# A change to a kernel

A Trainium2 kernel in Tile for eight cores. Each change is traced through the code before it is run; then its result is given, and at the end why.

## The inputs

From the reference program:

~~~python
kernel_name = 'mk_seq_postln_d1_jaxref_r8_44db34'
~~~

The reference program's inputs, by name, type and shape, before any split over the cores:

~~~text
L0_attn_hidden_states: bfloat16 [2, 1024, 512]
L0_attn_up_w: bfloat16 [128, 512]
L0_attn_gate_w: bfloat16 [128, 512]
L0_attn_local_point: bfloat16 [128]
L0_attn_local_approx_output: bfloat16 [512, 128]
L0_attn_fuse_weight: bfloat16 [512, 128, 6]
L0_attn_discount_factor: bfloat16 [6]
L0_attn_ffn_gate_w: bfloat16 [1248, 512]
L0_attn_ffn_up_w: bfloat16 [1248, 512]
L0_attn_ffn_down_w: bfloat16 [512, 1248]
L0_ffn_c1_w: bfloat16 [16, 512]
L0_ffn_c2_w: bfloat16 [1792, 16]
L0_ffn_w1: bfloat16 [1792, 512]
L0_ffn_w2t: bfloat16 [1792, 512]
~~~

## The kernel

This version passes the check below.

~~~python
import concourse.bass as bass
from concourse import mybir
from concourse.masks import make_identity
from concourse.replica_groups import get_dma_mask_from_physical, logical_to_physical_core_id
from concourse.libnrt import PhysicalAddress
BF = mybir.dt.bfloat16
F32 = mybir.dt.float32
ACT = mybir.ActivationFunctionType
OP = mybir.AluOpType
AX = mybir.AxisListType
ENG = mybir.EngineType
def input_shard_spec():
    return {"L0_attn_hidden_states": (None, ("core_a", "core_b", "hbm"), None)}
def kernel(tc, ins, outs):
    nc = tc.nc
    out = outs[0]
    H, S, F, G, I = 512, 128, 1248, 6, 1792
    NB = 14
    CH = NB * 32
    hs = ins["L0_attn_hidden_states"]
    gw, uw, lp = ins["L0_attn_gate_w"], ins["L0_attn_up_w"], ins["L0_attn_local_point"]
    lao, fuse, disc = ins["L0_attn_local_approx_output"], ins["L0_attn_fuse_weight"], ins["L0_attn_discount_factor"]
    fg, fu, fd = ins["L0_attn_ffn_gate_w"], ins["L0_attn_ffn_up_w"], ins["L0_attn_ffn_down_w"]
    c1, c2, w1, w2 = ins["L0_ffn_c1_w"], ins["L0_ffn_c2_w"], ins["L0_ffn_w1"], ins["L0_ffn_w2t"]
    with (
        tc.sbuf_pool(name="const", bufs=1) as cp,
        tc.sbuf_pool(name="work", bufs=3) as wp,
        tc.sbuf_pool(name="small", bufs=4) as sp,
        tc.psum_pool(name="acc", bufs=2) as accp,
        tc.psum_pool(name="mm", bufs=2) as mmp,
        tc.psum_pool(name="pi", bufs=2) as pip,
        tc.psum_pool(name="tp", bufs=2) as tpp,
        tc.manual_schedule(engines={ENG.PE, ENG.SP, ENG.DVE, ENG.Activation}),
    ):
        def ct(shape, name, dt=BF):
            return cp.tile(shape, dt, name=name)
        xT = ct([128, 4, 256], "xT")
        gwn, uwn = ct([128, H], "gwn"), ct([128, H], "uwn")
        gwT, uwT = ct([128, 4, S], "gwT"), ct([128, 4, S], "uwT")
        laoT = ct([128, H], "laoT")
        fgT, fuT = ct([128, 4, F], "fgT"), ct([128, 4, F], "fuT")
        fdT = ct([128, 10, H], "fdT")
        c1n, c1T = ct([16, H], "c1n"), ct([128, 4, 16], "c1T")
        c2n, c2x, c2T = ct([32, 56 * 16], "c2n"), ct([32, 56, 32], "c2x"), ct([32, I], "c2T")
        w1T, w2n = ct([128, 4, I], "w1T"), ct([128, 14, H], "w2n")
        fun, fuT6 = ct([128, 4, S, G], "fun"), ct([128, G, H], "fuT6")
        lpb, dcb = ct([128, 1], "lpb"), ct([128, G], "dcb")
        ident, wz = ct([128, 128], "ident"), ct([128, 512], "wz")
        T, L = nc.sync.dma_start_transpose, nc.sync.dma_start
        nc.vector.memset(wz[:], 0.0)
        T(out=xT[:], in_=hs[:, :, :].rearrange("b t h -> (b t) h"))
        nc.scalar.dma_start(out=gwn[:], in_=gw[:, :])
        nc.scalar.dma_start(out=uwn[:], in_=uw[:, :])
        nc.gpsimd.dma_start(out=lpb[:], in_=lp.rearrange("(p o) -> p o", o=1))
        nc.gpsimd.dma_start(out=dcb[:], in_=disc[:].unsqueeze(0).to_broadcast([128, G]))
        make_identity(nc, ident[:])
        fuv = fuse.rearrange("(j p) s g -> p j s g", p=128)
        FP = ((0, 256), (256, 512), (512, 768), (768, 1024), (1024, F))
        for i, (f0, f1) in enumerate(FP):
            T(out=fgT[:, :, f0:f1], in_=fg[f0:f1, :])
            T(out=fuT[:, :, f0:f1], in_=fu[f0:f1, :])
            if i < 4:
                L(out=fun[:, i], in_=fuv[:, i])
            if i == 1:
                L(out=c2n[:], in_=c2.rearrange("(p j) r -> p (j r)", p=32))
                L(out=c1n[:], in_=c1[:, :])
        T(out=laoT[:], in_=lao[:, :])
        T(out=fdT[:, 0:4, :], in_=fd[:, 0:512])
        T(out=fdT[:, 4:9, :], in_=fd[:, 512:1152])
        T(out=fdT[:, 9, :], in_=fd[:, F - 128:F])
        w2v = w2.rearrange("(j p) d -> p j d", p=128)
        for c in range(4):
            T(out=w1T[:, :, c * CH:(c + 1) * CH], in_=w1[c * CH:(c + 1) * CH, :])
        L(out=w2n[:, 0:7, :], in_=w2v[:, 0:7, :])
        L(out=w2n[:, 7:14, :], in_=w2v[:, 7:14, :])
        base, nd, e6 = ct([128, G], "base", F32), ct([128, G], "nd", F32), ct([128, G], "e6", F32)
        nc.gpsimd.memset(base[:], 2.718281828459045)
        nc.gpsimd.tensor_scalar(out=nd[:], in0=dcb[:], scalar1=-1.0, scalar2=None, op0=OP.mult)
        nc.gpsimd.tensor_tensor(out=e6[:], in0=base[:], in1=nd[:], op=OP.pow)
        lpf, eps = ct([128, 1], "lpf", F32), ct([128, 1], "eps", F32)
        nc.vector.tensor_copy(out=lpf[:], in_=lpb[:])
        nc.vector.memset(eps[:], 1e-5)
        nc.gpsimd.memset(c2x[:], 0.0)
        def mm(o, l, r, start=True, stop=True):
            nc.tensor.matmul(o, lhsT=l, rhs=r, start=start, stop=stop)
        def ptile():
            return tpp.tile([128, 768], BF, name="pt", tag="tp")
        def mtile(name, pool=mmp):
            return pool.tile([128, 512], F32, name=name, tag="t")
        def transpose4(dst, src, np_, w, eng):
            pt = ptile()
            for j in range(4):
                nc.tensor.transpose(pt[0:w, j * np_:(j + 1) * np_], src(j), ident[0:np_, 0:np_])
            eng(out=dst, in_=pt[0:w, 0:4 * np_])
        vcopy, acopy = nc.vector.tensor_copy, nc.scalar.copy
        pw = mtile("pw")
        for _ in range(7):
            mm(pw[:], wz[:, 0:128], wz[:])
        transpose4(gwT[:].rearrange("p j s -> p (j s)"), lambda j: gwn[:, j * 128:(j + 1) * 128], 128, 128, vcopy)
        transpose4(uwT[:].rearrange("p j s -> p (j s)"), lambda j: uwn[:, j * 128:(j + 1) * 128], 128, 128, vcopy)
        tm = ct([128, 7, 256], "tm")
        ps = pip.tile([128, 2, 256], F32, name="ps", tag="t")
        for i, w in enumerate((gwT, uwT)):
            for k in range(4):
                mm(ps[:, i, :], w[:, k, :], xT[:, k, :], k == 0, k == 3)
        d, d2, dk = ct([128, 256], "d", F32), ct([128, 256], "d2", F32), ct([128, 256], "dk", F32)
        nc.vector.tensor_scalar(out=d[:], in0=ps[:, 0, :], scalar1=lpf[:], scalar2=None, op0=OP.subtract)
        prev = ct([128, 256], "q0", F32)
        nc.vector.tensor_tensor(out=prev[:], in0=ps[:, 1, :], in1=d[:], op=OP.mult)
        acopy(out=tm[:, 6, :], in_=ps[:, 1, :])
        def powers():
            q = prev
            nc.vector.tensor_tensor(out=d2[:], in0=d[:], in1=d[:], op=OP.mult)
            nc.vector.scalar_tensor_tensor(out=dk[:], in0=d2[:], scalar=6.25, in1=d[:], op0=OP.is_le, op1=OP.mult)
            for m in range(G):
                if m:
                    qn = ct([128, 256], f"q{m}", F32)
                    nc.vector.tensor_tensor(out=qn[:], in0=q[:], in1=(dk if m == 4 else d)[:], op=OP.mult)
                    q = qn
                nc.scalar.activation(out=tm[:, m, :], in_=q[:], func=ACT.Copy, scale=e6[:, m:m + 1])
        act = ct([128, 10, 256], "act")
        def ffn_up(f):
            f0 = f * 128 if f < 9 else F - 128
            pf = (mmp, pip)[f % 2].tile([128, 2, 256], F32, name="pf", tag="t")
            for i, w in enumerate((fgT, fuT)):
                for k in range(4):
                    mm(pf[:, i, :], w[:, k, f0:f0 + 128], xT[:, k, :], k == 0, k == 3)
            sg = wp.tile([128, 256], F32, name="sg")
            nc.scalar.activation(out=sg[:], in_=pf[:, 0, :], func=ACT.Silu)
            nc.vector.tensor_tensor(out=act[:, f, :], in0=sg[:], in1=pf[:, 1, :], op=OP.mult)
            if f == 9:
                nc.vector.memset(act[0:32, 9, :], 0.0)
        def fuse_t(j):
            pt = ptile()
            for g in range(G):
                nc.tensor.transpose(pt[:, g * 128:(g + 1) * 128], fun[:, j, :, g], ident[:])
            (acopy if j % 2 else vcopy)(out=fuT6[:, :, j * 128:(j + 1) * 128], in_=pt[:].rearrange("p (g h) -> p g h", g=G))
        for i in range(5):
            ffn_up(2 * i)
            if i == 0:
                powers()
            ffn_up(2 * i + 1)
            if i < 4:
                fuse_t(i)
            if i == 2:
                nc.vector.tensor_copy(out=c2x[:, :, 0:16], in_=c2n[:].rearrange("p (j r) -> p j r", r=16))
            if i == 3:
                nc.vector.transpose(out=c2T[:].rearrange("r (p j) -> r j p", p=32), in_=c2x[:])
        warm = sp.tile([128, 1], F32, name="warm")
        nc.scalar.activation(out=warm[:], in_=eps[:], func=ACT.Sqrt)
        transpose4(c1T[:].rearrange("p j r -> p (j r)"), lambda j: c1n[:, j * 128:(j + 1) * 128], 16, 128, vcopy)
        accs = [accp.tile([128, 512], F32, name="acc", tag="acc") for _ in range(2)]
        def s_part(t):
            acc, tok = accs[t], slice(t * 128, (t + 1) * 128)
            mm(acc[:], tm[:, 6, tok], laoT[:], True, False)
            for k in range(4):
                mm(acc[:, k * 128:(k + 1) * 128], xT[:, k, tok], ident[:], False, False)
            for m in range(G):
                mm(acc[:], tm[:, m, tok], fuT6[:, m, :], False, False)
        def down(t, f0, f1):
            acc, tok = accs[t], slice(t * 128, (t + 1) * 128)
            for f in range(f0, f1):
                mm(acc[:], act[:, f, tok], fdT[:, f, :], False, f == 9)
        def layernorm(acc, dst):
            st, mv = sp.tile([128, 6], F32, name="st"), sp.tile([128, 2], F32, name="mv")
            nc.vector.bn_stats(out=st[:], in_=acc[:])
            nc.vector.bn_aggr(out=mv[:], in_=st[:])
            sd, rs = sp.tile([128, 1], F32, name="sd"), sp.tile([128, 1], F32, name="rs")
            nc.scalar.activation(out=sd[:], in_=mv[:, 1:2], func=ACT.Sqrt, bias=eps[:])
            nc.vector.reciprocal(out=rs[:], in_=sd[:])
            nc.vector.tensor_scalar(out=dst, in0=acc[:], scalar1=mv[:, 0:1], scalar2=rs[:], op0=OP.subtract, op1=OP.mult)
        xls = [ct([128, H], f"xl{t}") for t in range(2)]
        xlTs = [ct([128, 4, 128], f"xlT{t}") for t in range(2)]
        zs = [ct([16, 128], f"z{t}") for t in range(2)]
        def xl_t(t):
            transpose4(xlTs[t][:].rearrange("p k t -> p (k t)"), lambda k: xls[t][:, k * 128:(k + 1) * 128], 128, 128, acopy)
        def zmm(t):
            pz = mtile("pz", pip)
            for k in range(4):
                mm(pz[0:16, 0:128], c1T[:, k, :], xlTs[t][:, k, :], k == 0, k == 3)
            acopy(out=zs[t][:], in_=pz[0:16, 0:128])
        hms = [ct([128, I], f"hm{t}") for t in range(2)]
        hmTs = [ct([128, 14, 128], f"hmT{t}") for t in range(2)]
        hrs = [ct([128, I], f"hr{t}") for t in range(2)]
        def ph(t, c):
            cs = slice(c * CH, (c + 1) * CH)
            p = mtile("ph")
            for k in range(4):
                mm(p[:, 0:CH], xlTs[t][:, k, :], w1T[:, k, cs], k == 0, k == 3)
            nc.scalar.activation(out=hrs[t][:, cs], in_=p[:, 0:CH], func=ACT.Relu)
        def pi(t, c):
            cs = slice(c * CH, (c + 1) * CH)
            p = mtile("pi", pip)
            mm(p[:, 0:CH], zs[t][:], c2T[0:16, cs])
            bm = sp.tile([128, NB], F32, name="bm")
            pv = p[:, 0:CH].rearrange("p (b i) -> p b i", i=32)
            nc.vector.tensor_reduce(out=bm[:], in_=pv, axis=AX.X, op=OP.max)
            mk = wp.tile([128, CH], BF, name="mk")
            nc.vector.tensor_tensor(out=mk[:].rearrange("p (b i) -> p b i", i=32), in0=pv,
                                    in1=bm[:].unsqueeze(2).to_broadcast([128, NB, 32]), op=OP.is_ge)
            return mk
        def mask(t, c, mk):
            cs = slice(c * CH, (c + 1) * CH)
            nc.vector.tensor_tensor(out=hms[t][:, cs], in0=hrs[t][:, cs], in1=mk[:], op=OP.mult)
        accs2 = []
        def hm_t(t, j0, j1):
            pt = ptile()
            for j in range(j0, j1):
                nc.tensor.transpose(pt[:, (j - j0) * 128:(j - j0 + 1) * 128], hms[t][:, j * 128:(j + 1) * 128], ident[:])
            acopy(out=hmTs[t][:, j0:j1, :].rearrange("p j t -> p (j t)"), in_=pt[:, 0:(j1 - j0) * 128])
        def down2(t, j0, j1):
            acc = accs2[t]
            for j in range(j0, j1):
                mm(acc[:], hmTs[t][:, j, :], w2n[:, j, :], j == 0, j == 13)
                if j == 0:
                    for k in range(4):
                        mm(acc[:, k * 128:(k + 1) * 128], xlTs[t][:, k, :], ident[:], False, False)
        SEG = ((0, 3), (3, 7), (7, 10), (10, 14))
        s_part(0)
        down(0, 0, 10)
        layernorm(accs[0], xls[0][:])
        s_part(1)
        down(1, 0, 3)
        xl_t(0)
        down(1, 3, 5)
        zmm(0)
        down(1, 5, 7)
        mk = pi(0, 0)
        down(1, 7, 10)
        layernorm(accs[1], xls[1][:])
        ph(0, 0)
        mask(0, 0, mk)
        every = [ct([128, 8, H], f"every{t}") for t in range(2)]
        for t in range(2):
            nc.vector.tensor_copy(out=every[t][:, 0, 0:1], in_=hms[0][:, 0:1])
        ph(0, 1)
        mask(0, 1, pi(0, 1))
        ph(0, 2)
        mask(0, 2, pi(0, 2))
        ph(0, 3)
        xl_t(1)
        mask(0, 3, pi(0, 3))
        zmm(1)
        ph(1, 0)
        ph(1, 1)
        mask(1, 0, pi(1, 0))
        accs2.append(accp.tile([128, 512], F32, name="acc2", tag="acc"))
        accs2.append(accp.tile([128, 512], F32, name="acc2", tag="acc"))
        hm_t(0, *SEG[0])
        hm_t(0, *SEG[1])
        down2(0, *SEG[0])
        ph(1, 2)
        mask(1, 1, pi(1, 1))
        hm_t(0, *SEG[2])
        down2(0, *SEG[1])
        ph(1, 3)
        mask(1, 2, pi(1, 2))
        hm_t(0, *SEG[3])
        down2(0, *SEG[2])
        mask(1, 3, pi(1, 3))
        hm_t(1, *SEG[0])
        down2(0, *SEG[3])
        ys = ct([128, 2, H], "ys")
        layernorm(accs2[0], ys[:, 0, :])
        hm_t(1, *SEG[1])
        down2(1, *SEG[0])
        hm_t(1, *SEG[2])
        down2(1, *SEG[1])
        hm_t(1, *SEG[3])
        down2(1, *SEG[2])
        down2(1, *SEG[3])
        layernorm(accs2[1], ys[:, 1, :])
        with tc.collective(replica_groups=[list(range(8))], shared_outs=[e[:] for e in every], sems=2) as cc:
            for t in range(2):
                ov = out[t, :, :].rearrange("(r p) d -> p r d", p=128)
                for arm in tc.SwitchCoreId([ENG.Pool, ENG.SP], n=128):
                    rank = arm.logical % 8
                    first = arm.logical - rank
                    dst = logical_to_physical_core_id(first)
                    masks = [get_dma_mask_from_physical(logical_to_physical_core_id(first + r), dst) for r in range(1, 8)]
                    if rank == 0:
                        nc.sync.dma_start(out=ov[:, 0, :], in_=ys[:, t, :])
                        if t == 0:
                            cc.wait_entry_barrier(synchronizes=[every[t][:]])
                        cc.wait_inc(cc.sems[t], sum(m.bit_count() for m in masks), acquire=[every[t][:]])
                        nc.sync.dma_start(out=ov[:, 1:8, :], in_=every[t][:, 1:8, :])
                    else:
                        pa = PhysicalAddress.from_phys(dst, node_id=arm.node_id_4)
                        assert pa.rid == arm.pa.rid
                        cc.remote_dma(every[t][:, rank, :], ys[:, t, :], remote_sem=cc.sems[t], pid=pa.pnc,
                                      routing_id=pa.rid, dma_engine_mask=masks[rank - 1])
~~~

## The check

Each version is built for the chip and then run in the instruction-level simulator with its race detector on. The run must end, and the outputs must be finite and agree with the reference within bounds. A version can fail by a data race, a semaphore race, a deadlock, NaN or inf, wrong values, a read of memory that it has not written, or a refusal by the build. The simulator fills memory that was never written with NaN and refuses most reads of bytes that still belong to an earlier tile. Tile gives a tile its slot at its first write; tiles of one tag take their slots in the order in which the code first writes them, while other ready work may be reordered; a deadlock over slots is found when the kernel is built.

## Change 1, to the kernel above

~~~diff
--- before.py
+++ after.py
@@ -80,6 +80,8 @@
         lpf, eps = ct([128, 1], "lpf", F32), ct([128, 1], "eps", F32)
         nc.vector.tensor_copy(out=lpf[:], in_=lpb[:])
         nc.vector.memset(eps[:], 1e-5)
+        warm = [sp.tile([128, 1], F32, name="warm") for _ in range(2)]
+        nc.scalar.activation(out=warm[0][:], in_=eps[:], func=ACT.Silu)
         nc.gpsimd.memset(c2x[:], 0.0)
         def mm(o, l, r, start=True, stop=True):
             nc.tensor.matmul(o, lhsT=l, rhs=r, start=start, stop=stop)
@@ -108,16 +110,15 @@
         prev = ct([128, 256], "q0", F32)
         nc.vector.tensor_tensor(out=prev[:], in0=ps[:, 1, :], in1=d[:], op=OP.mult)
         acopy(out=tm[:, 6, :], in_=ps[:, 1, :])
-        def powers():
-            q = prev
-            nc.vector.tensor_tensor(out=d2[:], in0=d[:], in1=d[:], op=OP.mult)
-            nc.vector.scalar_tensor_tensor(out=dk[:], in0=d2[:], scalar=6.25, in1=d[:], op0=OP.is_le, op1=OP.mult)
-            for m in range(G):
-                if m:
-                    qn = ct([128, 256], f"q{m}", F32)
-                    nc.vector.tensor_tensor(out=qn[:], in0=q[:], in1=(dk if m == 4 else d)[:], op=OP.mult)
-                    q = qn
-                nc.scalar.activation(out=tm[:, m, :], in_=q[:], func=ACT.Copy, scale=e6[:, m:m + 1])
+        qs = [prev]
+        def power(m):
+            if m == 0:
+                nc.vector.tensor_tensor(out=d2[:], in0=d[:], in1=d[:], op=OP.mult)
+                nc.vector.scalar_tensor_tensor(out=dk[:], in0=d2[:], scalar=6.25, in1=d[:], op0=OP.is_le, op1=OP.mult)
+            else:
+                qs.append(ct([128, 256], f"q{m}", F32))
+                nc.vector.tensor_tensor(out=qs[m][:], in0=qs[m - 1][:], in1=(dk if m == 4 else d)[:], op=OP.mult)
+            nc.scalar.activation(out=tm[:, m, :], in_=qs[m][:], func=ACT.Copy, scale=e6[:, m:m + 1])
         act = ct([128, 10, 256], "act")
         def ffn_up(f):
             f0 = f * 128 if f < 9 else F - 128
@@ -137,17 +138,18 @@
             (acopy if j % 2 else vcopy)(out=fuT6[:, :, j * 128:(j + 1) * 128], in_=pt[:].rearrange("p (g h) -> p g h", g=G))
         for i in range(5):
             ffn_up(2 * i)
-            if i == 0:
-                powers()
+            if i < 3:
+                power(2 * i)
             ffn_up(2 * i + 1)
+            if i < 3:
+                power(2 * i + 1)
             if i < 4:
                 fuse_t(i)
             if i == 2:
                 nc.vector.tensor_copy(out=c2x[:, :, 0:16], in_=c2n[:].rearrange("p (j r) -> p j r", r=16))
             if i == 3:
                 nc.vector.transpose(out=c2T[:].rearrange("r (p j) -> r j p", p=32), in_=c2x[:])
-        warm = sp.tile([128, 1], F32, name="warm")
-        nc.scalar.activation(out=warm[:], in_=eps[:], func=ACT.Sqrt)
+        nc.scalar.activation(out=warm[1][:], in_=eps[:], func=ACT.Sqrt)
         transpose4(c1T[:].rearrange("p j r -> p (j r)"), lambda j: c1n[:, j * 128:(j + 1) * 128], 16, 128, vcopy)
         accs = [accp.tile([128, 512], F32, name="acc", tag="acc") for _ in range(2)]
         def s_part(t):
@@ -161,21 +163,27 @@
             acc, tok = accs[t], slice(t * 128, (t + 1) * 128)
             for f in range(f0, f1):
                 mm(acc[:], act[:, f, tok], fdT[:, f, :], False, f == 9)
-        def layernorm(acc, dst):
-            st, mv = sp.tile([128, 6], F32, name="st"), sp.tile([128, 2], F32, name="mv")
-            nc.vector.bn_stats(out=st[:], in_=acc[:])
-            nc.vector.bn_aggr(out=mv[:], in_=st[:])
-            sd, rs = sp.tile([128, 1], F32, name="sd"), sp.tile([128, 1], F32, name="rs")
+        def layernorm(acc, dst, stats=None, split=0):
+            mv = sp.tile([128, 2], F32, name="mv")
+            if stats is None:
+                stats = sp.tile([128, 1, 6], F32, name="st")
+                nc.vector.bn_stats(out=stats[:, 0, :], in_=acc[:])
+            nc.vector.bn_aggr(out=mv[:], in_=stats[:])
+            sd, rs, nm = (sp.tile([128, 1], F32, name=n) for n in ("sd", "rs", "nm"))
             nc.scalar.activation(out=sd[:], in_=mv[:, 1:2], func=ACT.Sqrt, bias=eps[:])
             nc.vector.reciprocal(out=rs[:], in_=sd[:])
-            nc.vector.tensor_scalar(out=dst, in0=acc[:], scalar1=mv[:, 0:1], scalar2=rs[:], op0=OP.subtract, op1=OP.mult)
+            nc.vector.tensor_scalar(out=nm[:], in0=mv[:, 0:1], scalar1=rs[:], scalar2=-1.0, op0=OP.mult, op1=OP.mult)
+            if split:
+                nc.vector.tensor_scalar(out=dst[:, 0:split], in0=acc[:, 0:split], scalar1=mv[:, 0:1], scalar2=rs[:],
+                                        op0=OP.subtract, op1=OP.mult)
+            nc.scalar.activation(out=dst[:, split:], in_=acc[:, split:], func=ACT.Identity, scale=rs[:], bias=nm[:])
         xls = [ct([128, H], f"xl{t}") for t in range(2)]
         xlTs = [ct([128, 4, 128], f"xlT{t}") for t in range(2)]
         zs = [ct([16, 128], f"z{t}") for t in range(2)]
         def xl_t(t):
             transpose4(xlTs[t][:].rearrange("p k t -> p (k t)"), lambda k: xls[t][:, k * 128:(k + 1) * 128], 128, 128, acopy)
         def zmm(t):
-            pz = mtile("pz", pip)
+            pz = mtile("pz")
             for k in range(4):
                 mm(pz[0:16, 0:128], c1T[:, k, :], xlTs[t][:, k, :], k == 0, k == 3)
             acopy(out=zs[t][:], in_=pz[0:16, 0:128])
@@ -218,16 +226,16 @@
         SEG = ((0, 3), (3, 7), (7, 10), (10, 14))
         s_part(0)
         down(0, 0, 10)
-        layernorm(accs[0], xls[0][:])
+        layernorm(accs[0], xls[0])
         s_part(1)
-        down(1, 0, 3)
+        down(1, 0, 2)
         xl_t(0)
-        down(1, 3, 5)
+        down(1, 2, 5)
         zmm(0)
-        down(1, 5, 7)
+        down(1, 5, 8)
         mk = pi(0, 0)
-        down(1, 7, 10)
-        layernorm(accs[1], xls[1][:])
+        down(1, 8, 10)
+        layernorm(accs[1], xls[1])
         ph(0, 0)
         mask(0, 0, mk)
         every = [ct([128, 8, H], f"every{t}") for t in range(2)]
@@ -236,29 +244,29 @@
         ph(0, 1)
         mask(0, 1, pi(0, 1))
         ph(0, 2)
+        xl_t(1)
         mask(0, 2, pi(0, 2))
         ph(0, 3)
-        xl_t(1)
+        zmm(1)
         mask(0, 3, pi(0, 3))
-        zmm(1)
         ph(1, 0)
-        ph(1, 1)
         mask(1, 0, pi(1, 0))
         accs2.append(accp.tile([128, 512], F32, name="acc2", tag="acc"))
         accs2.append(accp.tile([128, 512], F32, name="acc2", tag="acc"))
         hm_t(0, *SEG[0])
         hm_t(0, *SEG[1])
+        ph(1, 1)
+        mask(1, 1, pi(1, 1))
         down2(0, *SEG[0])
-        ph(1, 2)
-        mask(1, 1, pi(1, 1))
         hm_t(0, *SEG[2])
         down2(0, *SEG[1])
-        ph(1, 3)
         mask(1, 2, pi(1, 2))
         hm_t(0, *SEG[3])
+        ph(1, 2)
         down2(0, *SEG[2])
         mask(1, 3, pi(1, 3))
         hm_t(1, *SEG[0])
+        ph(1, 3)
         down2(0, *SEG[3])
         ys = ct([128, 2, H], "ys")
         layernorm(accs2[0], ys[:, 0, :])
@@ -268,8 +276,13 @@
         down2(1, *SEG[1])
         hm_t(1, *SEG[3])
         down2(1, *SEG[2])
-        down2(1, *SEG[3])
-        layernorm(accs2[1], ys[:, 1, :])
+        st2 = sp.tile([128, 2, 6], F32, name="st2")
+        for h in range(2):
+            hc = slice(h * 256, (h + 1) * 256)
+            for j in range(*SEG[3]):
+                mm(accs2[1][:, hc], hmTs[1][:, j, :], w2n[:, j, hc], False, j == 13)
+            nc.vector.bn_stats(out=st2[:, h, :], in_=accs2[1][:, hc])
+        layernorm(accs2[1], ys[:, 1, :], st2, 256)
         with tc.collective(replica_groups=[list(range(8))], shared_outs=[e[:] for e in every], sems=2) as cc:
             for t in range(2):
                 ov = out[t, :, :].rearrange("(r p) d -> p r d", p=128)
~~~

### Trace

1. The hunks, in diff order.
 - Warm-up: two `warm` tiles from `sp` (tag `warm`, 4 slots); a Silu on `warm[0]` reads `eps`.
 - `powers()` becomes `power(m)`, spread over three trips; touches `d2`, `dk`, `q1`..`q5`, `tm[:, 0..5, :]`.
 - The late `warm` becomes `warm[1]`.
 - `layernorm` gains `stats` and `split`, tile `nm`, and a ScalarE Identity for the final scale.
 - `zmm` takes `pz` from `mmp` instead of `pip`.
 - `down(1, ...)` is cut at 2, 5, 8, and the layernorm calls pass tiles.
 - `xl_t(1)`, `zmm(1)`, and the `ph(1, c)` / `mask(1, c, ...)` calls are reordered.
 - The last `down2(1, *SEG[3])` is split into two column halves, with `st2` and a `bn_stats` per half.

2. Warm-up. `nc.vector.memset(eps[:], 1e-5)` precedes the Silu in the code, so Tile orders ScalarE after VectorE. Both tiles fit within 4 slots, and nothing reads them. `warm[1]` is first written after `warm[0]`, in code order. Closed.

3. Powers. Does every `qs[m - 1]` exist when used? Trip i=0 runs `power(0)` and `power(1)`; i=1 runs 2 and 3; i=2 runs 4 and 5. `power(0)` writes `d2` and then `dk`. `power(1)` appends `q1` and multiplies `qs[0]` (`prev`) by `d`. `power(4)` uses `dk`, already written. All six slices `tm[:, 0..5, :]` are written before `s_part(0)`, and `tm[:, 6, :]` by the earlier `acopy`. The arithmetic matches the removed loop. Closed.

4. Layernorm. `stats[:, 0, :]` is a [128, 6] write and `bn_aggr` reads [128, 1, 6], the same six values. `nm = mean * rs * -1`, and Identity gives `rs*x + nm = (x - mean)*rs`. The Trainium skill's ScalarE page gives `func(scale * in + bias)` with per-partition [128,1] operands, so the form is legal. With `split=0`, `dst[:, 0:]` covers all 512 columns; with 256, VectorE writes 0:256 and ScalarE 256:512. Both engines read one PSUM bank, which would collide unordered, but Tile serializes any same-bank pair of engines within a tensor. Closed by that dependency.

5. `pz` in `mmp`. Two slots of tag `t`, shared with `ph` and `pf`. For `zmm(0)` the earlier users are the last even `pf` tiles, evacuated by the `sg` activation and the `act` multiply. For `zmm(1)` the earlier ones are `ph(0, 2)` and `ph(0, 3)`, each released by its Relu. Is there a cycle? `ph(0, 3)` precedes `zmm(1)` on PE and its Relu precedes the `pz` copy on ScalarE; none of these waits on a later instruction. Closed.

6. Token-0 order. `down(1, 0, 2)`, `(2, 5)`, `(5, 8)`, `(8, 10)` still cover 0..9 once, with f == 9 last. `pi(0, 0)` follows `zmm(0)`; `ph(0, 0)` precedes `mask(0, 0, mk)`; likewise 1, 2 and 3: `ph(0, 3)`, `zmm(1)`, `mask(0, 3, ...)`. `xl_t(1)` follows `layernorm(accs[1], xls[1])`. Closed.

7. Token-1 order, with the reordered calls written out: `ph(1, 0)`, `mask(1, 0)`, `hm_t(0)` for two segments, `ph(1, 1)`, `mask(1, 1)`, `down2(0, SEG[0])`, `hm_t(0, SEG[2])`, `down2(0, SEG[1])`, `mask(1, 2)`, `hm_t(0, SEG[3])`, `ph(1, 2)`, `down2(0, SEG[2])`, `mask(1, 3)`, `hm_t(1, SEG[0])`, `ph(1, 3)`. Does each mask come after its Relu? The writer is `out=hrs[t][:, cs]` in `ph`; the reader is `in0=hrs[t][:, cs]` in `mask`.
 - c=0: columns 0:448, written by `ph(1, 0)`, then read. Good.
 - c=1: columns 448:896, written by `ph(1, 1)`, then read. Good.
 - c=2: columns 896:1344 are read by `mask(1, 2, pi(1, 2))`, while `ph(1, 2)` comes after it and after `hm_t(0, *SEG[3])`. Not written yet.
 - c=3: columns 1344:1792 are read by `mask(1, 3, ...)`, with `ph(1, 3)` after `hm_t(1, *SEG[0])`. Not written yet.

8. Could another line fill `hrs[1][:, 896:1344]` first? `hrs` is made by `ct`, one tile per name in a `bufs=1` pool; there is no memset of it, and its only writer is the Relu in `ph`. Could scheduling move the Relu ahead? Dependencies follow the traced order: the mask's read meets no earlier write of those bytes, and the later Relu becomes a write after that read, so it waits for the mask. VectorE and ScalarE are also in the manual schedule. The Relu therefore lands after the read on every schedule. That edge also means no race is left between the two, and no deadlock: `ph(1, 2)` waits only on an earlier mask, which needs `pi(1, 2)` alone.

9. What the read yields. `hms[1][:, 896:1344]` is the unwritten bytes multiplied by `mk`. The simulator fills unwritten memory with NaN, and NaN times 0 or 1 stays NaN. If the read were let through, `hm_t(1, ...)` would transpose it for tiles 7..13, `down2(1, ...)` would sum it into `accs2[1]`, and `ys[:, 1, :]` would be NaN. The earliest event is nonetheless the read of never-written bytes.

10. Split last segment. Columns 0:256 and 256:512 of `accs2[1]` each get j = 10..13 with start False. The Trainium skill's PSUM page says a matmul without `first_mm` adds where the bit is set; j == 0 set all 512 columns. `bn_stats` on half 0 and the matmuls of half 1 touch one bank and are serialized by Tile. `st2` is fully written before `bn_aggr` reads it as [128, 2, 6], two equal counts of 256.

11. Weighing. Warm-up, powers, layernorm and the `pz` move close. `mask(1, 2, ...)` reads `hrs[1][:, 896:1344]` ahead of its sole writer, certain on every schedule, and `mask(1, 3, ...)` repeats it. The forecast is a failure on a read of memory never written; NaN spreading from it is the nearest alternative label.

Verdict before the run: it reads memory that it has not written, or goes out of bounds (chance of passing: 3 in 100).

### Result

The version read memory that it had not written, or went out of bounds.

~~~text
concourse.bass_interp.WorkerFailure: Worker process crashed during simulation: 1 (exit code 1), 2 (exit code 1), 3 (exit code 1), 4 (exit code 1), 5 (exit code 1), 6 (exit code 1), 7 (exit code 1), 8 (exit code 1)
Worker 1 raised RuntimeError: Attempt to read data for sbuf tensor hr1_420 (id: 67) accessed memory that's uninitialized
(The other workers' errors are in this exception's `raised`, and on stderr.)
~~~

## Why change 1 failed

Another version passed the same check. Against the failing version (the hunks that bear on the fault; 4 others are left out):

~~~diff
--- before.py
+++ after.py
@@ -260,16 +261,19 @@
         down2(0, *SEG[0])
         hm_t(0, *SEG[2])
         down2(0, *SEG[1])
-        mask(1, 2, pi(1, 2))
+        mk = pi(1, 2)
         hm_t(0, *SEG[3])
         ph(1, 2)
+        mask(1, 2, mk)
         down2(0, *SEG[2])
-        mask(1, 3, pi(1, 3))
+        mk = pi(1, 3)
         hm_t(1, *SEG[0])
         ph(1, 3)
+        mask(1, 3, mk)
         down2(0, *SEG[3])
         ys = ct([128, 2, H], "ys")
-        layernorm(accs2[0], ys[:, 0, :])
+        layernorm(accs2[0][0], ys[:, 0, :])
+        accs2.append([p.tile([128, 256], F32, name="acc2h", tag=t) for p, t in ((accp, "acc"), (pip, "t"))])
         hm_t(1, *SEG[1])
         down2(1, *SEG[0])
         hm_t(1, *SEG[2])
~~~

`mask(t, c, mk)` reads `in0=hrs[t][:, cs]`, and the only writer of those bytes is the Relu in `ph(t, c)`, `out=hrs[t][:, cs]`. The change puts `mask(1, 2, pi(1, 2))` before `ph(1, 2)`, and `mask(1, 3, pi(1, 3))` before `ph(1, 3)`. With `CH` = 448, the first reads `hrs[1][:, 896:1344]` and the second 1344:1792.

Tile takes dependencies from the order of the traced code, so the later Relu waits for the mask, not the reverse. The message names `hr1` as uninitialized. It gives no columns; the mask at c=2 comes first in the code and is the likely one.

In the earlier kernel, `ph(1, 2)` stood before `mask(1, 1, ...)` and `ph(1, 3)` before `mask(1, 2, ...)`, which gave each mask its Relu.

The printed hunk of the repair keeps `mk = pi(1, 2)` and `mk = pi(1, 3)` early and calls `mask` after the matching `ph`. That is a cure: the data now exists before the read.

The rule (a read must follow its writer in the code) comes from the code and the message. A chip would be harmed as well: `hms[1]` would hold stale SBUF bytes times a mask, hence wrong token-1 outputs (not run).

The trace in hindsight. The forecast was right, and for the right cause. Steps 7 and 8 decided it: two masks precede their only writers, and Tile orders each later Relu behind the read.

Step 9 is false in one place: it says of columns 896:1344 "transpose it for tiles 7..13". 896/128 = 7 and 1344/128 = 10.5, so that range covers tiles 7 to 9 and half of 10; the rest of 10 and 11 to 13 belong to c=3. The NaN spread it describes is not run. Step 8 is too narrow where it says that `ph(1, 2)` "waits only on an earlier mask": it also needs `xlTs[1]` from `xl_t(1)` and a slot of `mmp`, which the Relu of `ph(1, 0)` frees; both come earlier in the code, so its finding of no deadlock does not change.

The result settles the read of `hr1`. It does not settle step 10: the split of the last segment inside one `accs2[1]` bank was not reached as a verdict, and the passing version uses two tiles instead.

To carry over. When calls that produce and consume a slice are reordered to overlap engines, list for each index the writer and the reader in code order, since Tile makes a later writer wait for an earlier read.
